# A change to a kernel

A Trainium2 kernel in Tile for eight cores. Each change is traced through the code before it is run; then its result is given, and at the end why.

## The inputs

From the reference program:

~~~python
kernel_name = 'mk_audio_tower_d1_tok_audfeat512_r4_e307fc'
~~~

The reference program's inputs, by name, type and shape, before any split over the cores:

~~~text
x: bfloat16 [128, 256, 128]
L0_tok_ln_gamma: bfloat16 [128]
L0_tok_ln_beta: bfloat16 [128]
L0_tok_W: bfloat16 [512, 128]
L0_tok_b: bfloat16 [128]
L0_attn_Wq: bfloat16 [128, 128]
L0_attn_Wk: bfloat16 [128, 128]
L0_attn_Wv: bfloat16 [128, 128]
L0_attn_Wb: bfloat16 [8, 128]
L0_attn_mixing: bfloat16 [8, 128]
L0_attn_Wd: bfloat16 [128, 128]
L0_attn_bd: bfloat16 [128]
L0_ffn_w_gating: bfloat16 [128, 6]
L0_ffn_gamma: bfloat16 [128]
L0_ffn_w1: bfloat16 [6, 128, 512]
L0_ffn_w2: bfloat16 [6, 512, 128]
~~~

## The kernel

This version passes the check below.

~~~python
import numpy as np
import concourse.bass as bass
from concourse import mybir
FP = mybir.dt.float32
BF = mybir.dt.bfloat16
HF = mybir.dt.float16
I32 = mybir.dt.int32
ACT = mybir.ActivationFunctionType
OP = mybir.AluOpType
AX = mybir.AxisListType
P = "L0_"
NT, TG = 8, 2
G = NT // TG
TK = TG * 128
H, DH, E, HC = 8, 16, 6, 4
QD = 5
NEWTON1 = (1, 2, 3)
NEWTON = (0, 1)
NEWTON2 = (2, 3)
MD = 4
def input_shard_spec():
    return {"x": (("core_a", "core_b", "hbm"), None, None)}
def _bf(a):
    import ml_dtypes
    return np.ascontiguousarray(a).astype(ml_dtypes.bfloat16)
def _constants():
    a = np.zeros((128, 256), np.float32)
    a[:, 0:128] = np.eye(128)
    a[:, 128:256] = np.eye(128) - 1.0 / 128
    b = np.zeros((128, 256 + 16 + 512 + 12), np.float32)
    for b2 in range(2):
        for t in range(2):
            for k in range(16):
                row = b2 * 32 + t * 16 + k
                b[row, t * 128 + b2 * 64 : t * 128 + b2 * 64 + 64] = 1.0
                b[row, 256 + k] = 1.0
    for h in range(8):
        b[h, 272 + h * 64 : 272 + h * 64 + 64] = 1.0
    b[:, 784:796] = np.tile(np.arange(8, 2, -1), 2)
    return _bf(a), _bf(b)
def kernel(tc, ins, outs):
    nc = tc.nc
    x = ins["x"]
    out = outs[0]
    groups = [list(range(8))]
    ca, cb_ = _constants()
    d_a = nc.inline_tensor(ca, name="c_a")
    d_b = nc.inline_tensor(cb_, name="c_b")
    V, S, T, GP = nc.vector, nc.scalar, nc.tensor, nc.gpsimd
    with (
        tc.sbuf_pool(name="const", bufs=1) as cp,
        tc.sbuf_pool(name="work", bufs=3) as wp,
        tc.sbuf_pool(name="keep", bufs=4) as kp,
        tc.psum_pool(name="psa", bufs=1) as psa,
        tc.psum_pool(name="pss", bufs=2) as pst,
        tc.psum_pool(name="psm", bufs=2) as psm,
        tc.psum_pool(name="psc", bufs=1) as psc,
        tc.psum_pool(name="psy", bufs=2) as psy,
    ):
        with tc.block(schedule_with_timeline_sim=True):
            xs = cp.tile([128, NT, 512], BF, name="xs")
            xv = x.rearrange("b (s four) e -> (b s) (four e)", four=4).rearrange("(t p) f -> p t f", p=128)
            cA = cp.tile([128, 256], BF, name="cA")
            cB = cp.tile([128, 796], BF, name="cB")
            wtok = cp.tile([128, 4, 128], BF, name="wtok")
            wnat = cp.tile([128, 4, 128], BF, name="wnat")
            nat = cp.tile([19, 128], BF, name="nat")
            rows = cp.tile([1, 2, 128], BF, name="rows")
            wg = cp.tile([128, 6], BF, name="wg")
            w1 = cp.tile([128, E, 512], BF, name="w1")
            w2 = cp.tile([128, HC, E, 128], BF, name="w2")
            nc.scalar.dma_start(cA[:], d_a[:, :])
            nc.sync.dma_start(xs[:, 0:2, :], xv[:, 0:2, :])
            nc.scalar.dma_start(wtok[:], ins[P + "tok_W"].rearrange("(j e) d -> e j d", j=4))
            for i, (n, k) in enumerate((("tok_ln_gamma", 1), ("tok_ln_beta", 1), ("ffn_gamma", 1))):
                GP.dma_start(nat[16 + i : 17 + i, :], ins[P + n].rearrange("(o e) -> o e", o=1))
            GP.dma_start(nat[0:8, :], ins[P + "attn_mixing"][:, :])
            GP.dma_start(nat[8:16, :], ins[P + "attn_Wb"][:, :])
            nc.sync.dma_start(xs[:, 2:4, :], xv[:, 2:4, :])
            GP.dma_start(rows[:, 0, :], ins[P + "tok_b"].rearrange("(o e) -> o e", o=1))
            GP.dma_start(rows[:, 1, :], ins[P + "attn_bd"].rearrange("(o e) -> o e", o=1))
            nc.sync.dma_start(xs[:, 4:8, :], xv[:, 4:8, :])
            for i, n in enumerate(["Wq", "Wk", "Wv", "Wd"]):
                nc.sync.dma_start(wnat[:, i, :], ins[P + "attn_" + n][:, :])
            nc.sync.dma_start(cB[:], d_b[:, :])
            nc.sync.dma_start(wg[:], ins[P + "ffn_w_gating"][:, :])
            nc.sync.dma_start(w1[:], ins[P + "ffn_w1"].rearrange("e d h -> d e h"))
            for c in range(HC):
                nc.sync.dma_start(
                    w2[:, c], ins[P + "ffn_w2"].rearrange("e (c p) d -> c p e d", p=128)[c]
                )
            identb = cA[:, 0:128]
            cenb = cA[:, 128:256]
            sel = cB[:, 0:256].rearrange("p (t s) -> p t s", t=2)
            m16 = cB[0:64, 256:272]
            dh1 = cB[:, 272:784]
            tie = cB[:, 784:796].rearrange("p (t e) -> p t e", t=2)
            phases = {}
            def phase(k, inst):
                phases.setdefault(k, []).append(inst)
            LNEXP, EXP, GELU = "natural_log_exp_and_others", "exp_and_others", "gelu_and_others"
            phase(("p", 0), S.preload_act_table_set(LNEXP))
            ones = cp.tile([128, 128], BF, name="ones")
            GP.memset(ones[:], 0.0)
            GP.memset(ones[0:1, :], 1.0)
            brow = cp.tile([128, 128], HF, name="brow")
            bdrow = cp.tile([128, 128], BF, name="bdrow")
            cbTs = cp.tile([128, G, TK], BF, name="cbTs")
            nms = cp.tile([128, 2, 16, 32], BF, name="nms")
            for z_ in (brow, bdrow):
                GP.memset(z_[:], 0.0)
            V.memset(cbTs[:].rearrange("p g t -> p (g t)").bitcast(FP), 0.0)
            V.memset(nms[:].rearrange("p a c l -> p (a c l)").bitcast(FP), 0.0)
            ident = cp.tile([128, 128], HF, name="ident")
            V.tensor_copy(ident[:], identb)
            cen = cp.tile([128, 128], HF, name="cen")
            V.tensor_copy(cen[:], cenb)
            wide = cp.tile([128, 2, 192], HF, name="wide")
            GP.memset(wide[:], 0.0)
            GP.tensor_copy(wide[:, :, 64:128], identb.rearrange("p (m u) -> p u m", u=2))
            def shift(t, u):
                return wide[:, u, 64 - 64 * t : 192 - 64 * t]
            epst = cp.tile([128, 3], FP, name="epst")
            GP.memset(epst[:, 2:3], 1e-6)
            GP.memset(epst[:, 0:1], 1e-5)
            GP.memset(epst[:, 1:2], 1e-10)
            pw = psm.tile([128, 1024], BF, name="pw", tag="m")
            T.transpose(pw[:, 0:19], nat[:], identb[0:19, 0:19])
            col = cp.tile([128, 20], FP, name="col")
            V.tensor_copy(col[:, 0:19], pw[:, 0:19])
            colb = cp.tile([128, 20], BF, name="colb")
            V.tensor_copy(colb[:, 0:19], pw[:, 0:19])
            mixT, gam, fgam = col[:, 0:8], col[:, 16:17], col[:, 18:19]
            wtg = cp.tile([128, 4, 128], HF, name="wtg")
            V.tensor_scalar(wtg[:], wtok[:], gam, None, OP.mult)
            pc = psc.tile([128, 512], FP, name="pc", tag="c")
            T.matmul(pc[:], cen[:], wtg[:].rearrange("p j d -> p (j d)"), start=True, stop=True)
            wtc = cp.tile([128, 4, 128], HF, name="wtc")
            S.copy(wtc[:].rearrange("p j d -> p (j d)"), pc[:])
            pb = pst.tile([128, 512], FP, name="pb", tag="s")
            for j in range(4):
                T.matmul(pb[0:1, 0:128], colb[:, 17:18], wtok[:, j, :], start=(j == 0), stop=(j == 3))
            V.tensor_tensor(brow[0:1, :], pb[0:1, 0:128], rows[:, 0, :], OP.add)
            GP.tensor_copy(bdrow[0:1, :], rows[:, 1, :])
            def rsqrt(ve, n, tag):
                y = wp.tile([128, n], FP, name="y", tag=tag + "y")
                V.tensor_scalar(y[:].bitcast(I32), ve.bitcast(I32), -0.5, float(0x5F375A86), OP.mult, OP.add)
                a = wp.tile([128, n], FP, name="a", tag=tag + "a")
                for _ in range(2):
                    V.tensor_tensor(a[:], y[:], y[:], OP.mult)
                    V.scalar_tensor_tensor(a[:], a[:], -0.5, ve, OP.mult, OP.mult)
                    V.scalar_tensor_tensor(y[:], a[:], 1.5, y[:], OP.add, OP.mult)
                return y
            wT = cp.tile([128, 4, 128], BF, name="wT")
            wc = cp.tile([128, 392], HF, name="wc")
            def prepare():
                pv = psy.tile([128, 512], BF, name="pv", tag="y")
                for i in range(4):
                    T.transpose(pv[:, i * 128 : (i + 1) * 128], wnat[:, i, :], identb)
                S.copy(wT[:].rearrange("p i d -> p (i d)"), pv[:])
                pq = psy.tile([128, 512], FP, name="pq", tag="y")
                T.matmul(pq[:, 0:384], cenb, wT[:, 0:3, :].rearrange("p i d -> p (i d)"), start=True, stop=True)
                T.matmul(pq[:, 384:392], cenb, colb[:, 8:16], start=True, stop=True)
                S.copy(wc[:], pq[:, 0:392])
                yield
            hs, xTs, atts, h2s, fTs = {}, {}, {}, {}, {}
            A, C, M, SC, Y = (psa, "a"), (psc, "c"), (psm, "m"), (pst, "s"), (psy, "y")
            STAGE1 = (A, C, Y, Y)
            STAGE4 = (C, A, SC, M)
            def stage1(g):
                n = TG * 4
                st = wp.tile([128, n, 6], FP, name="st")
                for t in range(TG):
                    for j in range(4):
                        V.bn_stats(st[:, t * 4 + j, :], xs[:, g * TG + t, j * 128 : (j + 1) * 128])
                q = wp.tile([128, n], FP, name="q")
                dm = wp.tile([128, n], FP, name="dm")
                V.tensor_tensor(dm[:], st[:, :, 1], st[:, :, 4], OP.subtract)
                if g not in NEWTON1:
                    V.tensor_tensor(q[:], st[:, :, 2], st[:, :, 5], OP.add)
                    V.scalar_tensor_tensor(dm[:], dm[:], 32.0, dm[:], OP.mult, OP.mult)
                    V.tensor_tensor(q[:], q[:], dm[:], OP.add)
                    r = wp.tile([128, n], FP, name="r")
                    phase(("t", g), S.activation(r[:], q[:], ACT.Ln, scale=1.0 / 128, bias=epst[:, 2:3]))
                    phase(("t", g), S.activation(r[:], r[:], ACT.Exp, scale=-0.5))
                else:
                    V.scalar_tensor_tensor(q[:], st[:, :, 2], 128 * 1e-6, st[:, :, 5], OP.add, OP.add)
                    V.scalar_tensor_tensor(dm[:], dm[:], 0.25, dm[:], OP.mult, OP.mult)
                    V.scalar_tensor_tensor(q[:], q[:], 1.0 / 128, dm[:], OP.mult, OP.add)
                    r = rsqrt(q[:], n, "tk")
                yield
                xr = wp.tile([128, TG, 4, 128], HF, name="xr")
                for t in range(TG):
                    if g < 1 and t == 1:
                        for j in range(4):
                            V.tensor_scalar(xr[:, t, j, :], xs[:, g * TG + t, j * 128 : (j + 1) * 128],
                                            r[:, t * 4 + j : t * 4 + j + 1], None, OP.mult)
                        continue
                    GP.tensor_tensor(
                        xr[:, t], xs[:, g * TG + t, :].rearrange("p (j e) -> p j e", j=4),
                        r[:, t * 4 : t * 4 + 4].unsqueeze(2).broadcast_to([128, 4, 128]), OP.mult,
                    )
                yield
                pool, tag = STAGE1[g]
                pt = pool.tile([128, 1024], HF, name="pt", tag=tag)
                for t in range(TG):
                    for j in range(4):
                        k = t * 4 + j
                        T.transpose(pt[:, k * 128 : (k + 1) * 128], xr[:, t, j, :], ident[:])
                xnT = wp.tile([128, 1024], HF, name="xnT")
                if g < 2:
                    for t in range(TG):
                        S.copy(xnT[:, t * 512 : (t + 1) * 512], pt[:, t * 512 : (t + 1) * 512])
                else:
                    S.copy(xnT[:], pt[:])
                yield
                hps = pool.tile([128, 512], FP, name="hps", tag=tag)
                for t in range(TG):
                    ht = hps[:, t * 128 : (t + 1) * 128]
                    for j in range(4):
                        k = t * 4 + j
                        T.matmul(ht, xnT[:, k * 128 : (k + 1) * 128], wtc[:, j, :], start=(j == 0), stop=False)
                    T.matmul(ht, ones[:], brow[:], start=False, stop=True)
                h = kp.tile([128, TG, 128], FP, name="h")
                phase(("s", g), S.activation(h[:].rearrange("p t d -> p (t d)"), hps[:, 0:TK], ACT.Gelu))
                hs[g] = h
            def transposed(o, name, pool, tag):
                pt1 = pool.tile([128, 1024], HF, name="pt1", tag=tag)
                for t in range(TG):
                    T.transpose(pt1[:, t * 128 : (t + 1) * 128], o[:, t, :], ident[:])
                oT = wp.tile([128, TK], HF, name=name)
                S.copy(oT[:], pt1[:, 0:TK])
                return oT
            def aggregate(src, tag):
                st = wp.tile([128, TG, 6], FP, name="st1", tag=tag + "st")
                mv = wp.tile([128, TG, 2], FP, name="mv", tag=tag + "mv")
                for t in range(TG):
                    V.bn_stats(st[:, t, :], src[:, t, :])
                    V.bn_aggr(mv[:, t, :], st[:, t, :])
                return mv
            def stage2(g):
                h = hs[g]
                mv = aggregate(h, "l1")
                if g in NEWTON:
                    ve = wp.tile([128, TG], FP, name="ve1")
                    V.tensor_scalar(ve[:], mv[:, :, 1], 1e-5, None, OP.add)
                    r = rsqrt(ve[:], TG, "l1")
                else:
                    ln = wp.tile([128, TG], FP, name="ln1")
                    phase(("r", g), S.activation(ln[:], mv[:, :, 1], ACT.Ln, bias=epst[:, 0:1]))
                    r = wp.tile([128, TG], FP, name="r1")
                    phase(("r", g), S.activation(r[:], ln[:], ACT.Exp, scale=-0.5))
                o = wp.tile([128, TG, 128], HF, name="x1")
                GP.tensor_tensor(o[:], h[:], r[:].unsqueeze(2).broadcast_to([128, TG, 128]), OP.mult)
                xT = transposed(o, "xT", psa, "a")
                yield
                qkp = psa.tile([128, 512], FP, name="qkp", tag="a")
                T.matmul(qkp[:, 0:TK], wc[:, 0:128], xT[:], start=True, stop=True)
                T.matmul(qkp[:, TK : 2 * TK], wc[:, 128:256], xT[:], start=True, stop=True)
                qkT = wp.tile([128, 2, TK], BF, name="qkT")
                S.copy(qkT[:].rearrange("p a t -> p (a t)"), qkp[:])
                yield
                vps = psa.tile([128, 512], FP, name="vps", tag="a")
                for t in range(TG):
                    T.matmul(vps[:, t * 128 : (t + 1) * 128], xT[:, t * 128 : (t + 1) * 128], wc[:, 256:384],
                             start=True, stop=True)
                T.matmul(vps[0:8, TK : 2 * TK], wc[:, 384:392], xT[:], start=True, stop=True)
                yield
                vx = wp.tile([128, TG, H, DH + 1], BF, name="vx")
                GP.memset(vx[:, :, :, DH : DH + 1], 1.0)
                S.copy(vx[:, :, :, 0:DH], vps[:, 0:TK].rearrange("p (t h d) -> p t h d", t=TG, h=H))
                cbT = cbTs[:, g, :]
                S.copy(cbT[0:8, :], vps[0:8, TK : 2 * TK])
                qh = wp.tile([128, H, TK], BF, name="qh")
                GP.tensor_tensor(
                    qh[:, QD:H, :], qkT[:, 0, :].unsqueeze(1).broadcast_to([128, H - QD, TK]),
                    mixT[:, QD:H].unsqueeze(2).broadcast_to([128, H - QD, TK]), OP.mult,
                )
                for hh in range(QD):
                    V.tensor_scalar(qh[:, hh, :], qkT[:, 0, :], mixT[:, hh : hh + 1], None, OP.mult)
                atts[g] = (qkT, vx, cbT, qh)
            def stage3(g):
                qkT, vx, cbT, qh = atts[g]
                sps = []
                m1 = wp.tile([128, TG * 16], BF, name="mx1")
                for t in range(TG):
                    sp = (psy if g % 2 else pst).tile([128, 512], FP, name="sp", tag="y" if g % 2 else "s")
                    T.matmul(sp[:], cbT[:, t * 128 : (t + 1) * 128], dh1, start=True, stop=True, skip_group_check=True)
                    for b2 in range(2):
                        c0 = t * 128 + b2 * 64
                        T.matmul(sp[b2 * 64 : b2 * 64 + 64, :], qkT[:, 1, c0 : c0 + 64], qh[:, :, c0 : c0 + 64],
                                 start=False, stop=True, skip_group_check=True)
                    V.tensor_reduce(m1[:, t * 16 : (t + 1) * 16], sp[:].rearrange("p (c l) -> p c l", l=32), AX.X, OP.max,
                                    apply_transpose=True)
                    sps.append(sp)
                yield
                mps = psm.tile([128, 1024], BF, name="mps", tag="m")
                T.transpose(mps[0:32, 0:128], m1[:], identb)
                neg = wp.tile([64, 32], BF, name="neg")
                for b2 in range(2):
                    V.tensor_reduce(
                        neg[b2 * 32 : b2 * 32 + 32, :],
                        mps[0:32, b2 * 64 : b2 * 64 + 64].rearrange("p (s l) -> p l s", s=2),
                        AX.X, OP.max, negate=True,
                    )
                nm = nms[:, g % 2]
                GP.tensor_tensor(
                    nm[0:64], m16.unsqueeze(2).broadcast_to([64, 16, 32]),
                    neg[:].unsqueeze(1).broadcast_to([64, 16, 32]), OP.mult,
                )
                yield
                cx = psm.tile([128, TG, H, DH + 1], FP, name="cx", tag="m")
                for t in range(TG):
                    sp = sps[t]
                    T.matmul(sp[:], sel[:, t, :], nm.rearrange("p c l -> p (c l)"),
                             start=False, stop=True, skip_group_check=True)
                    pT = wp.tile([128, H, 64], BF, name="pT")
                    phase(("a", g), S.activation(pT[:].rearrange("p h l -> p (h l)"), sp[:], ACT.Exp, scale=0.25))
                    for hh in range(H):
                        for b2 in range(2):
                            b = slice(b2 * 64, b2 * 64 + 64)
                            T.matmul(cx[b, t, hh, :], pT[b, hh, :], vx[b, t, hh, :], start=True, stop=True)
                yield
                rc = wp.tile([128, TG, H], FP, name="rc")
                V.reciprocal(rc[:], cx[:, :, :, DH])
                ctx = kp.tile([128, TG, 128], HF, name="ctx")
                V.tensor_tensor(
                    ctx[:].rearrange("p t (h d) -> p (t h) d", h=H),
                    cx[:].rearrange("p t h d -> p (t h) d")[:, :, 0:DH],
                    rc[:].rearrange("p t h -> p (t h)").unsqueeze(2).broadcast_to([128, TG * H, DH]), OP.mult,
                )
                h2s[g] = ctx
            def stage4(g):
                ctx, h = h2s[g], hs[g]
                pool, tag = STAGE4[g]
                cT = transposed(ctx, "cT", pool, tag)
                yield
                ops = pool.tile([128, 512], FP, name="ops", tag=tag)
                for t in range(TG):
                    ot = ops[:, t * 128 : (t + 1) * 128]
                    T.matmul(ot, cT[:, t * 128 : (t + 1) * 128], wT[:, 3, :], start=True, stop=False)
                    T.matmul(ot, ones[:], bdrow[:], start=False, stop=True)
                h2 = kp.tile([128, TG, 128], FP, name="h2")
                V.tensor_tensor(
                    h2[:].rearrange("p t d -> p (t d)"), ops[:, 0:TK], h[:].rearrange("p t d -> p (t d)"), OP.add
                )
                mv = aggregate(h2, "l2")
                h2h = wp.tile([128, TG, 128], HF, name="h2h")
                GP.tensor_copy(h2h[:], h2[:])
                if g in NEWTON2:
                    ve = wp.tile([128, 2, TG], FP, name="ve2")
                    V.tensor_scalar(ve[:, 0, :], mv[:, :, 1], 1.0 + 1e-5, 1e-10, OP.mult, OP.add)
                    V.tensor_scalar(ve[:, 1, :], mv[:, :, 1], 1e-5, None, OP.add)
                    rr = rsqrt(ve[:].rearrange("p a t -> p (a t)"), 2 * TG, "l2")
                else:
                    ln = wp.tile([128, 2, TG], FP, name="ln2")
                    phase(("g", g), S.activation(ln[:, 0, :], mv[:, :, 1], ACT.Ln, scale=1.0 + 1e-5, bias=epst[:, 1:2]))
                    rr = wp.tile([128, TG], FP, name="rr")
                    phase(("g", g), S.activation(rr[:], ln[:, 0, :], ACT.Exp, scale=-0.5))
                    phase(("g", g), S.activation(ln[:, 1, :], mv[:, :, 1], ACT.Ln, bias=epst[:, 0:1]))
                o = wp.tile([128, TG, 128], HF, name="x2")
                for t in range(TG):
                    V.tensor_scalar(o[:, t, :], h2[:, t, :], mv[:, t, 0:1], rr[:, t : t + 1], OP.subtract, OP.mult)
                yield
                pt2 = pool.tile([128, 1024], HF, name="pt2", tag=tag)
                for t in range(TG):
                    T.transpose(pt2[:, t * 128 : (t + 1) * 128], o[:, t, :], ident[:])
                pq2 = pt2[:, 0:TK].rearrange("p (q u) -> p u q", u=2)
                fT = wp.tile([128, TK], HF, name="fT")
                S.copy(fT[:].rearrange("p (u q) -> p u q", u=2), pq2)
                fg = wp.tile([128, TK], HF, name="fg")
                S.activation(fg[:].rearrange("p (u q) -> p u q", u=2), pq2, ACT.Copy, scale=fgam)
                rt = wp.tile([128, TG], FP, name="rt")
                rth = wp.tile([128, TG], HF, name="rth")
                if g in NEWTON2:
                    V.tensor_tensor(rt[:], ve[:, 0, :], rr[:, 0:TG], OP.mult)
                    V.tensor_tensor(rth[:], rt[:], rr[:, TG : 2 * TG], OP.mult)
                else:
                    V.tensor_tensor(rt[:], ln[:, 0, :], ln[:, 1, :], OP.subtract)
                    phase(("g", g), S.activation(rth[:], rt[:], ACT.Exp, scale=0.5))
                yield
                lps = pool.tile([128, 512], FP, name="lps", tag=tag)
                for u in range(2):
                    T.matmul(lps[:, u * 6 : u * 6 + 6], fT[:, u * 128 : (u + 1) * 128], wg[:], start=True, stop=True)
                for u in range(2):
                    for t in range(TG):
                        T.matmul(lps[:, 16 + u : 17 + u], shift(t, u), rth[:, t : t + 1], start=(t == 0), stop=(t == TG - 1))
                lv = lps[:, 0 : TG * 6].rearrange("p (t e) -> p t e", t=TG)
                def bc(a):
                    return a.unsqueeze(2).broadcast_to([128, TG, 6])
                l1 = wp.tile([128, TG], FP, name="gl1")
                V.tensor_reduce(l1[:], lv, AX.X, OP.max)
                mk = wp.tile([128, TG, 6], FP, name="mk")
                for t in range(TG):
                    V.scalar_tensor_tensor(mk[:, t, :], lv[:, t, :], l1[:, t : t + 1], tie[:, t, :], OP.is_ge, OP.mult)
                kx = wp.tile([128, TG], BF, name="kx")
                V.tensor_reduce(kx[:], mk[:], AX.X, OP.max)
                yield
                kps = pool.tile([128, 512], FP, name="kps", tag=tag)
                for t in range(TG):
                    T.matmul(kps[:, t * 128 : (t + 1) * 128], kx[:, t : t + 1].broadcast_to([128, 128]), identb,
                             start=True, stop=True)
                kb = wp.tile([128, TK], HF, name="kb")
                S.copy(kb[:], kps[:, 0:TK])
                mb = wp.tile([128, E, TK], HF, name="mb")
                xm = wp.tile([128, E, TK], HF, name="xm")
                for e in reversed(range(E)):
                    V.tensor_scalar(mb[:, e, :], kb[:], float(8 - e), None, OP.is_equal)
                for eng, e0, e1 in ((GP, MD, E), (V, 0, MD)):
                    eng.tensor_tensor(
                        xm[:, e0:e1, :], mb[:, e0:e1, :], fg[:].unsqueeze(1).broadcast_to([128, e1 - e0, TK]), OP.mult
                    )
                yield
                lg = wp.tile([128, TG, 6], FP, name="lg")
                V.tensor_tensor(lg[:], lv, bc(l1[:]), OP.subtract)
                V.tensor_tensor(lg[:], lg[:], bc(lps[:, 16:18]), OP.mult)
                eg = wp.tile([128, TG, 6], FP, name="eg")
                phase(("e", g), S.activation(lg[:], lg[:], ACT.Tanh, scale=0.5))
                V.tensor_scalar(eg[:], lg[:], -1.0, 1.0, OP.mult, OP.add)
                V.reciprocal(eg[:], eg[:])
                V.scalar_tensor_tensor(eg[:], lg[:], 1.0, eg[:], OP.add, OP.mult)
                V.tensor_tensor(mk[:], tie, bc(kx[:]), OP.is_equal)
                z = wp.tile([128, TG], FP, name="z")
                V.tensor_reduce(z[:], eg[:], AX.X, OP.add)
                V.scalar_tensor_tensor(eg[:], mk[:], 0.5, eg[:], OP.is_lt, OP.mult)
                s2 = wp.tile([128, TG], FP, name="s2")
                V.tensor_reduce(s2[:], eg[:], AX.X, OP.max)
                V.scalar_tensor_tensor(z[:], z[:], 1e-9, s2[:], OP.mult, OP.add)
                V.tensor_scalar(z[:], z[:], 1.0, None, OP.add)
                gt = wp.tile([128, TG], FP, name="gt")
                V.reciprocal(gt[:], z[:])
                cg = wp.tile([128, TG, 6], FP, name="cg")
                V.tensor_tensor(cg[:], mk[:], bc(gt[:]), OP.mult)
                dg = wp.tile([128, TG, E, 128], HF, name="dg")
                for t in range(TG):
                    GP.tensor_tensor(
                        dg[:, t], ident[:].unsqueeze(1).broadcast_to([128, E, 128]),
                        cg[:, t, :].unsqueeze(2).broadcast_to([128, E, 128]), OP.mult,
                    )
                fTs[g] = (xm, dg, h2h)
            def stage5(g):
                xm, dg, h2h = fTs[g]
                hid = wp.tile([128, HC, TK], BF, name="hid")
                for c2 in range(HC // 2):
                    ph = psy.tile([128, 512], FP, name="ph", tag="y")
                    for ci in range(2):
                        c = c2 * 2 + ci
                        for e in range(E):
                            T.matmul(ph[:, ci * TK : (ci + 1) * TK], w1[:, e, c * 128 : (c + 1) * 128], xm[:, e, :],
                                     start=(e == 0), stop=(e == E - 1))
                    yield
                    phase(("f", g), S.activation(hid[:, c2 * 2 : c2 * 2 + 2, :].rearrange("p c t -> p (c t)"), ph[:], ACT.Gelu))
                ysb = wp.tile([128, TG, E, 128], HF, name="ysb")
                for t in range(TG):
                    for eh in range(2):
                        yp = psy.tile([128, 384], FP, name="yp", tag="y")
                        for c in range(HC):
                            T.matmul(yp[:], hid[:, c, t * 128 : (t + 1) * 128],
                                     w2[:, c, eh * 3 : eh * 3 + 3, :].rearrange("p e d -> p (e d)"),
                                     start=(c == 0), stop=(c == HC - 1))
                        yield
                        S.copy(ysb[:, t, eh * 3 : eh * 3 + 3, :].rearrange("p e d -> p (e d)"), yp[:])
                fin = psy.tile([128, 512], FP, name="fin", tag="y")
                for u in range(2):
                    dst = fin[:, u * 128 : u * 128 + 128]
                    for t in range(TG):
                        T.matmul(dst, shift(t, u), h2h[:, t, :], start=(t == 0), stop=False)
                    for e in range(E):
                        T.matmul(dst, dg[:, u, e, :], ysb[:, u, e, :], start=False, stop=(e == E - 1))
                yield
                ob = wp.tile([128, 256], BF, name="ob")
                S.copy(ob[:], fin[:, 0:256])
                every = wp.tile([128, 8, TK], BF, name="every")
                with tc.collective(replica_groups=groups, shared_outs=[every[:]], sems=1) as cc:
                    (recv,) = cc.sems
                    cc.remote_dma_broadcast_einops(
                        every[:], ob[:], remote_sem=recv, repeat="R p f -> S p R f"
                    )
                    cc.wait_inc(recv, 16, acquire=[every[:]])
                ov = out.rearrange("b s d -> (b s) d").rearrange("(r g p u) d -> g p r (u d)", r=8, g=G, u=2)[g]
                nc.sync.dma_start(ov, every[:])
            def chain(*gens):
                for x_ in gens:
                    yield from x_
            def pre(k, table):
                phase(("p", k), S.preload_act_table_set(table))
                yield
            def weave(*gens):
                live = list(gens)
                while live:
                    for x_ in list(live):
                        try:
                            next(x_)
                        except StopIteration:
                            live.remove(x_)
            def run(*gens):
                for x_ in gens:
                    for _ in x_:
                        pass
            run(stage1(0), pre(1, GELU), prepare(), stage1(1), stage2(0), stage3(0))
            run(stage1(2), stage2(1), stage1(3), pre(2, LNEXP), stage3(1), stage2(2))
            run(stage4(0), stage3(2), stage2(3), stage3(3), stage4(1), stage4(2), stage4(3))
            run(pre(3, GELU), stage5(0), stage5(1), stage5(2), stage5(3))
            order = [
                ["p0", "t0"],
                ["p1", "s0", "s1", "s2", "s3"],
                ["p2", "a0", "a1", "a2", "a3", "r2", "r3", "g0", "g1"],
                ["p3", "e0", "e1", "f0", "e2", "f1", "e3", "f2", "f3"],
            ]
            info = mybir.DependencyInfo(mybir.DependencyClass.NoSync, mybir.DependencyReason.DATA)
            prev = []
            for names in order:
                steps = [[n] for n in names if n[0] == "p"] + [[n for n in names if n[0] != "p"]]
                for step in steps:
                    cur = [i_ for n in step for i_ in phases[(n[0], int(n[1:]))]]
                    for c in cur:
                        for p_ in prev:
                            tc.add_manual_dep(c.ins, p_.ins.name, info, reason="table")
                    prev = cur
~~~

## The check

Each version is built for the chip and then run in the instruction-level simulator with its race detector on. The run must end, and the outputs must be finite and agree with the reference within bounds. A version can fail by a data race, a semaphore race, a deadlock, NaN or inf, wrong values, a read of memory that it has not written, or a refusal by the build. The simulator fills memory that was never written with NaN and refuses most reads of bytes that still belong to an earlier tile. Tile gives a tile its slot at its first write; tiles of one tag take their slots in the order in which the code first writes them, while other ready work may be reordered; a deadlock over slots is found when the kernel is built. The race detector takes semaphore waits and drains, with what follows from them, as order. Queue order serves between TensorE's matmuls and transposes, except in the row-tile case below; on another engine it does not order a compute instruction's write after an earlier compute instruction's read, whatever the distance. It also counts as data races, when nothing orders them, two engines on one PSUM bank and 32-partition quadrant, reads included; two matmuls from different row tiles of one tiling mode into one bank and quadrant; and two Pool instructions in which different Q7 cores both read or both write the same 16 partitions, the cores being counted from each operand's start partition. A wait on an engine's compute instruction covers its earlier compute instructions. Most reads of SBUF or PSUM bytes last written under another tensor's name are refused, padding included.

## Change 1, to the kernel above

~~~diff
--- before.py
+++ after.py
@@ -166,7 +166,8 @@
             hs, xTs, atts, h2s, fTs = {}, {}, {}, {}, {}
             A, C, M, SC, Y = (psa, "a"), (psc, "c"), (psm, "m"), (pst, "s"), (psy, "y")
             STAGE1 = (A, C, Y, Y)
-            STAGE4 = (C, A, SC, M)
+            SCORES = (SC, Y, SC, SC)
+            STAGE4 = (C, A, C, M)
             def stage1(g):
                 n = TG * 4
                 st = wp.tile([128, n, 6], FP, name="st")
@@ -284,7 +285,7 @@
                 sps = []
                 m1 = wp.tile([128, TG * 16], BF, name="mx1")
                 for t in range(TG):
-                    sp = (psy if g % 2 else pst).tile([128, 512], FP, name="sp", tag="y" if g % 2 else "s")
+                    sp = SCORES[g][0].tile([128, 512], FP, name="sp", tag=SCORES[g][1])
                     T.matmul(sp[:], cbT[:, t * 128 : (t + 1) * 128], dh1, start=True, stop=True, skip_group_check=True)
                     for b2 in range(2):
                         c0 = t * 128 + b2 * 64
@@ -498,14 +499,16 @@
                     for _ in x_:
                         pass
             run(stage1(0), pre(1, GELU), prepare(), stage1(1), stage2(0), stage3(0))
-            run(stage1(2), stage2(1), stage1(3), pre(2, LNEXP), stage3(1), stage2(2))
-            run(stage4(0), stage3(2), stage2(3), stage3(3), stage4(1), stage4(2), stage4(3))
-            run(pre(3, GELU), stage5(0), stage5(1), stage5(2), stage5(3))
+            run(stage2(1), stage1(2), stage4(0), stage1(3), pre(2, LNEXP), stage3(1), stage2(2))
+            run(stage3(2), stage2(3), pre(3, GELU), pre(4, LNEXP), stage3(3), stage4(1), stage4(2), stage4(3))
+            run(stage5(0), pre(5, GELU), stage5(1), stage5(2), stage5(3))
             order = [
                 ["p0", "t0"],
                 ["p1", "s0", "s1", "s2", "s3"],
-                ["p2", "a0", "a1", "a2", "a3", "r2", "r3", "g0", "g1"],
-                ["p3", "e0", "e1", "f0", "e2", "f1", "e3", "f2", "f3"],
+                ["p2", "a0", "a1", "r2", "r3", "g0", "a2"],
+                ["p3", "e0", "f0"],
+                ["p4", "a3", "g1"],
+                ["p5", "e1", "e2", "f1", "e3", "f2", "f3"],
             ]
             info = mybir.DependencyInfo(mybir.DependencyClass.NoSync, mybir.DependencyReason.DATA)
             prev = []
~~~

### Trace

1. The diff, hunk by hunk.
 - Hunk 1 adds `SCORES = (SC, Y, SC, SC)` and changes `STAGE4[2]` from `SC` to `C`, so stage4(2) moves from PSUM tag "s" (2 slots) to tag "c" (1 slot).
 - Hunk 2 makes `sp` in stage3 take pool and tag from `SCORES[g]`. Only g=3 changes, from tag "y" to tag "s".
 - Hunk 3 reorders the emission: stage2(1) before stage1(2), stage4(0) before stage1(3), and stage3(3) after two new preloads. stage5(0) comes before `pre(5, GELU)`.
 - Hunk 4 rewrites `order`: p2 holds a0 a1 r2 r3 g0 a2, p3 holds e0 f0, p4 holds a3 g1, p5 holds e1 e2 f1 e3 f2 f3. Only NoSync edges on the scalar engine change.

2. Names and lookups. `SC` and `Y` are defined two lines before `SCORES`, as `(pst, "s")` and `(psy, "y")`. `SCORES[g][0].tile(..., tag=SCORES[g][1])` therefore gives pst/"s" for g = 0, 2, 3 and psy/"y" for g = 1. The keys in `order` must exist in `phases`. p0 is recorded directly, and p1 to p5 come from `pre(1)` to `pre(5)`. t exists for g=0 only (`NEWTON1` is 1,2,3), r for 2 and 3, g for 0 and 1, and s, a, e, f for 0 to 3. Each is listed exactly once, so there is no KeyError and no unordered activation.

3. Tables. Does each function run under its set? a, r and g use Exp and Ln under p2 or p4, both LNEXP. e uses Tanh and f uses Gelu under p3 or p5, both GELU, and the earlier version already ran the two together in that set. The loop ties every `cur` to every `prev`, so p3 follows all of p2's group, p4 follows e0 and f0, and p5 follows a3 and g1. The other scalar work is `S.copy` and `ACT.Copy`; the Trainium skill ("ScalarE: Activation LUTs") says copy is filler in every set.

4. PSUM space. Pools are 1+2+2+1+2 = 8 tiles of one 2 KiB bank each, and `sp` [128,512] fp32 is one bank. No pool changed, so eight banks still hold.

5. Tag "s" by hand, two slots: pb, sp0(g0), sp1(g0), sp0(g2), sp1(g2), sp0(g3), sp1(g3). The g=2 pair waits for a0's reads of the g=0 pair, and a0 lies in p2. The g=3 pair waits for a2, which is in p2, while its own reader a3 is in p4. Does a2 need anything in p3 or p4? Its ancestors are stage2(2) with r2, and mps/cx on tag "m" after stage3(1) with a1, all in p2. The chain runs forward only.

6. Tag "y", two slots: pv, pq, pt(2), hps(2), pt(3), hps(3), sp0(1), sp1(1), then stage5's tiles in the order 0, 1, 2, 3. sp(1) needs hps(3) read by s3, in p1, and is freed by a1 in p2. ph of stage5(0) needs a1 and xm(0), and f0 then reads it in p3. No sp(3) stands between any more. Could f0 wait for a3, which is ordered after it? With g=3 on "y" it would have, since sp(3) is emitted before ph(0). Hunk 2 put sp(3) on "s", so no edge leads from a3 to f0.

7. Tag "c", one slot: pc, stage1(1) pt and hps, stage4(0) pt1, ops, pt2, lps, kps, then the same five for stage4(2). Does kps block on lps, which is read later in the text by `V.tensor_tensor(lg[:], lv, bc(l1[:]), OP.subtract)` and by the `lps[:, 16:18]` multiply? Those reads need l1 and lps, neither of which needs kps, and other ready work may be reordered; so both lg instructions run, lps is released, and kps is written. For stage4(2), `lg` is the third tile of a three-slot tag, so it has a slot. stage4(2)'s pt1 needs stage4(0)'s kps released by the kb copy, which waits on nothing in p3.

8. Tag "a", one slot: stage1(0), stage2(0), (1), (2), (3), then stage4(1). stage2(2) and (3) need r2 and r3 in p2; stage4(1) needs g1 in p4. vps(3) is released by `S.copy` and needs no later phase. Tag "m" runs stage3(0) to (3), then stage4(3), with phases p2, p2, p2, p4 in step with the tag order. Nothing in p3 stands on a3's cx.

9. Emission of stage4(0) before stage1(3). g0 waits for p2, which waits for s3. Does s3 wait for anything of stage4(0)? stage1(3) uses tag "y" and work tags st, q, dm, xr, xnT, tky, tka; stage4(0) uses "c" and its own names. No slot is shared. Were xT and cT, or x1 and x2, to share a tag, the order would be 0, 1, stage4(0), 2, 3, where stage4(0) needs a0 or g0 and stage2(2) needs r2, all p2; that also advances.

10. Three-slot work tags, fourth use. xm(3) waits for stage5(0)'s ph matmuls: two ph tiles in two "y" slots, free after a1. dg(3) and h2h(3) wait for fin(0), which needs e0, f0 and the yp tiles; e0 and f0 lie in p3 and none of fin(0)'s ancestors is in p5. qh(3), qkT(3), vx(3) wait for stage3(0), closed by a0. The fourth `lg`, `fg`, `rth` follow the first's readers likewise. `h`, `ctx` and `h2` have four slots for four tiles.

11. Buffers shared outside tags. `nms[:, g % 2]` is written by stage3(2) after stage3(0)'s `sel` matmuls read it, and by stage3(3) after stage3(1)'s. Text order keeps these pairs, and Tile tracks the write after read. `cbTs[:, g, :]` is private to g and zeroed first, so rows 8 to 127 stay written. sp(3) on its new bank begins with a 128-partition `start=True` matmul over all 512 columns, the same sequence as g=2.

12. e0's edge to p3 points at an instruction emitted later. Such a forward edge is how a0 in run 1 already hangs on p2 in run 2, and the data graph beneath has no path from e0 to any of a1, r2, r3, a2. The collectives keep their order 0 to 3 with three `every` slots; stage5's body is untouched.

13. Weighing. The riskiest new access is stage5(0) in p3 ahead of a3: `ph` on tag "y" would form a cycle if sp(3) were still there, and `SCORES[3] = SC` closes it. Next is stage4(2) on the single "c" bank, closed by lg not needing kps. The forecast is that the build finds a schedule and the values are unchanged.

Verdict before the run: it passes the check (chance of passing: 88 in 100).

### Result

The version passed the check.

## Why change 1 passed

A near version deadlocked:

~~~text
concourse.bass_interp.DeadlockException: Deadlock detected!
Tile ph_1194 (needed by I-1195, InstMatmult from kernel.py::449) is waiting for a slot of tag 'y' of pool 'psy' (bufs=2); all of that tag's slots are held by sp_847, sp_852.
If the tiles on a line above must be live at the same time, raise bufs= for their tag or give some of them another tag.
Core 0, ins I-845, InstLoadActFuncSet from kernel.py::486 deadlocked waiting for instruction I-1207, InstActivation from kernel.py::452 to start in instruction I-845
Core 0, ins I-845, InstLoadActFuncSet from kernel.py::486 deadlocked waiting for instruction I-1221, InstActivation from kernel.py::452 to start in instruction I-845
[cut]
~~~

From that version to this one:

~~~diff
--- before.py
+++ after.py
@@ -167,5 +167,6 @@
             A, C, M, SC, Y = (psa, "a"), (psc, "c"), (psm, "m"), (pst, "s"), (psy, "y")
             STAGE1 = (A, C, Y, Y)
-            STAGE4 = (C, A, SC, M)
+            SCORES = (SC, Y, SC, SC)
+            STAGE4 = (C, A, C, M)
             def stage1(g):
                 n = TG * 4
@@ -285,5 +286,5 @@
                 m1 = wp.tile([128, TG * 16], BF, name="mx1")
                 for t in range(TG):
-                    sp = (psy if g % 2 else pst).tile([128, 512], FP, name="sp", tag="y" if g % 2 else "s")
+                    sp = SCORES[g][0].tile([128, 512], FP, name="sp", tag=SCORES[g][1])
                     T.matmul(sp[:], cbT[:, t * 128 : (t + 1) * 128], dh1, start=True, stop=True, skip_group_check=True)
                     for b2 in range(2):
~~~

The easiest place to break was the order p3 (e0, f0) before p4 (a3, g1). `sp` for g=3 is first written in stage3(3), ahead of stage5(0)'s `ph`, and its last reader is a3, the `ACT.Exp` activation. On tag "y" the `ph` of stage5(0) would need a slot that only a3 frees, while p4 follows f0 through the manual edges.

The lines that hold are `SCORES = (SC, Y, SC, SC)` and the `sp` allocation that uses it. They place `sp` for g=3 on "s", where its predecessors are the g=2 tiles, freed by a2 in p2.

The near version kept `tag="y" if g % 2 else "s"`. Its message says `ph_1194` waits for tag 'y', held by `sp_847, sp_852`, and that table load I-845 waits for activations I-1207 and I-1221. I-845 is preload p4, emitted just before stage3(3): no other table load is put by `order` directly behind Gelus of stage5, and the two activations are the f0 Gelus. The cycle is ph, sp(3), a3, p4, f0, ph.

The rule comes from the section on the check and from the message: a tag's slots go in the code's order of first write, and when all of that tag's slots are held, a tile waits until an earlier one is released. The near version gave no program. `STAGE4[2]` moving to "c" is not in this cycle; no run shown separates it from the `SCORES` edit.

On a chip. No chip run of this version is shown, and a pass in the simulator leaves that open.

The trace in hindsight. The forecast was right, by the right cause. Step 6 decided it: it asks whether f0 could wait for a3 and names the same cycle that the near version's message prints.

Step 8 is incomplete: "Tag "m" runs stage3(0) to (3), then stage4(3)" omits `pw`, which is first on that tag. `pw` is freed by the copies to `col` and `colb`, so the conclusion stands. Step 1 is wrong to call both preloads before stage3(3) new: `pre(3, GELU)` was already in the last run and is only moved, while `pre(4, LNEXP)` and `pre(5, GELU)` are new. Its "Hunk 4" is the second half of the diff's third hunk. Neither slip touches the argument.

The rest recounts correctly: eight PSUM banks, seven tiles on "s", and five stage4 tiles per use of "c". Step 9's tag-sharing case is conditional on unprinted tag naming and advances either way. The pass settles the doubts about `kps` behind `lps`, the forward edge from e0 to p3, and the fourth use of three-slot tags, for the simulator and build only.

To carry over. When activation phases are reordered by manual edges, check for each PSUM tag that no tile whose last reader is in a later phase is first written before a tile that an earlier phase needs, and count that against the tag's slots.
